# A change to a kernel

A Trainium2 kernel in raw Bass. Each change is traced through the code before it is run; then its result is given, and at the end why.

## The inputs

From the reference program:

~~~python
kernel_name = 'mk_gnn_preln_d2_gnn_r32_069f83'
~~~

The reference program's inputs, by name, type and shape:

~~~text
x: float32 [3125, 256]
src: int32 [50000]
dst: int32 [50000]
edge_type_16: int32 [50000]
edge_weight1: float32 [50000, 1]
L0_gnn_W_pool: float32 [256, 256]
L0_gnn_b_pool: float32 [256]
L0_gnn_W_self: float32 [256, 256]
L0_gnn_b_self: float32 [256]
L0_gnn_W_neigh: float32 [256, 256]
L0_gnn_b_neigh: float32 [256]
L1_gnn_task_embedding: float32 [256]
L1_gnn_edge_emb: float32 [16, 256]
L1_gnn_msg_W: float32 [256, 256]
L1_gnn_msg_b: float32 [256]
L1_gnn_att_W1: float32 [1024, 256]
L1_gnn_att_b1: float32 [256]
L1_gnn_att_W2: float32 [256, 1]
L1_gnn_att_b2: float32 [1]
L1_gnn_edge_scale: float32 []
L1_gnn_ma_W1: float32 [256, 512]
L1_gnn_ma_b1: float32 [512]
L1_gnn_ma_W2: float32 [512, 512]
L1_gnn_ma_b2: float32 [512]
L1_gnn_up_W1: float32 [512, 256]
L1_gnn_up_b1: float32 [256]
L1_gnn_up_W2: float32 [256, 256]
L1_gnn_up_b2: float32 [256]
L1_gnn_ua_W1: float32 [256, 512]
L1_gnn_ua_b1: float32 [512]
L1_gnn_ua_W2: float32 [512, 512]
L1_gnn_ua_b2: float32 [512]
L1_gnn_ln_g: float32 [256]
L1_gnn_ln_b: float32 [256]
~~~

## The kernel

This version passes the check below. Parts that the changes do not touch are left out, as marked.

~~~python
import concourse.bass as bass
from concourse import mybir
from contextlib import ExitStack
from itertools import count
def gnn_two_layers(nc, A, out):
    fp32, bf16, i32 = mybir.dt.float32, mybir.dt.bfloat16, mybir.dt.int32
    ALU, ACT, AX = mybir.AluOpType, mybir.ActivationFunctionType, mybir.AxisListType
    P = 128
    N, D = A["x"].shape
    E = A["src"].shape[0]
    TY = A["L1_gnn_edge_emb"].shape[0]
    WIN = P - TY
    NT = -(-N // WIN)
    LAST = N - (NT - 1) * WIN
    GN = 4
    NG = NT // GN
    assert NG * GN == NT and D == 2 * P
    ROW = 512
    ER = -(-E // ROW)
    EL = E - (ER - 1) * ROW
    BLK = 32
    FLD = 5
    NB = ER * ROW // BLK
    SG = 4
    RB = P // BLK
    SLOTS = (E + NT * (BLK - 1 + P - 1)) // P
    NGR = -(-SLOTS // SG)
    SLOTS = NGR * SG
    assert NGR % 2 == 1 and NGR % 3 == 2 and NGR <= P
    RC = -(-SLOTS * RB // P)
    NPAD = 4000.0
    NEG = 3.0e38
    GW = SG * P
    CH = -(-E // P)
    CL = E - (P - 1) * CH
    BJ = 8
    NBJ = -(-CH // BJ)
    HJ = 8
    NHJ = -(-CH // HJ)
    GJ = 4
    NGJ = -(-CH // GJ)
    assert 0 < CL <= CH
    hist_d = nc.dram_tensor("hist_d", [P * CH + 1, D], fp32, kind="Internal").ap()
    link_d = nc.dram_tensor("link_d", [P], fp32, kind="Internal").ap()
    blocks_d = nc.dram_tensor("blocks_d", [NB + 1, FLD * BLK], fp32, kind="Internal").ap()
    want_d = nc.dram_tensor("want_d", [RC * P], i32, kind="Internal").ap()
    rec_d = nc.dram_tensor("rec_d", [RC * P, FLD * BLK], fp32, kind="Internal").ap()
    win_d = nc.dram_tensor("win_d", [SLOTS], i32, kind="Internal").ap()
    node_row_d = nc.dram_tensor("node_row_d", [SLOTS * P], bf16, kind="Internal").ap()
    type_row_d = nc.dram_tensor("type_row_d", [SLOTS * P], bf16, kind="Internal").ap()
    hp_d = nc.dram_tensor("hp_d", [NT * WIN, D], fp32, kind="Internal").ap()
    ph_d = nc.dram_tensor("ph_d", [NT * WIN, 2 * D], fp32, kind="Internal").ap()
    def bc(ap2, m):
        p, n = ap2.shape
        return ap2.rearrange("p (a n) -> p a n", a=1).to_broadcast([p, m, n])
    def bi(ap2, m):
        p, n = ap2.shape
        return ap2.rearrange("p (n a) -> p n a", a=1).to_broadcast([p, n, m])
    def prow(ap1, p):
        return ap1.rearrange("(a n) -> a n", a=1).to_broadcast([p, ap1.shape[0]])
    top = ExitStack()
    with top:
        def sbt(name, shape, dt, ctx=top):
            return ctx.enter_context(nc.sbuf_tensor(name, shape, dt))
        ps = top.enter_context(nc.psum_tensor("ps", [P, 8 * 512], fp32))
# ... lines 66 to 87 left out
        def bank(b, n=1):
            return ps[:, b * 512:(b + n) * 512]
# ... lines 90 to 108 left out
        with b1:
            def s(name, shape, dt):
                return sbt(name, shape, dt, b1)
            def s2(name, shape, dt, n=2):
                return [sbt(f"{name}{r}", shape, dt, b1) for r in range(n)]
            def sem(name):
                first_sems.append(nc.alloc_semaphore(name))
                return first_sems[-1]
# ... lines 117 to 156 left out
            def tiles(i):
                return range(i * GN, (i + 1) * GN)
# ... lines 159 to 169 left out
            def x_parts(i):
                return 16 if i < NG - 1 else 48
# ... lines 172 to 204 left out
                def root(i):
                    eng.wait_ge(var_ready, i + 1)
                    eng.activation(sd[:, i * GN:(i + 1) * GN], ve[:, i * GN:(i + 1) * GN], ACT.Sqrt).then_inc(sd_ready, 1)
# ... lines 208 to 230 left out
            def _(eng):
                eng.memset(ident[:, :], 0.0).then_inc(id_set, 1)
                eng.wait_ge(id_set, 1)
                eng.affine_select(out=ident[:, :], in_=ident[:, :], compare_op=ALU.not_equal, fill=1.0,
                                  base=0, pattern=[[-1, P]], channel_multiplier=1).then_inc(id_set, 1)
                eng.iota(io_i[:, :], [[1, P]], base=0, channel_multiplier=0).then_inc(io_set, 1)
                eng.iota(pc_i[:, :], [[0, 1]], base=0, channel_multiplier=1).then_inc(io_set, 1)
# ... lines 238 to 320 left out
        def has(g):
            return not isinstance(g, int) or 0 <= g < NGR
        def wait(eng, sem, n):
            if not isinstance(n, int) or n > 0:
                eng.wait_ge(sem, n)
# ... lines 326 to 336 left out
        def windows(eng, g):
            n = next(load_no)
            regs = [eng.alloc_register(name=f"win{n}_{k}") for k in range(SG)]
            eng.load(regs, wins[0:1, bass.ds(g * SG, SG)])
            return [eng.snap(r, donate=True, min_val=0, max_val=NT) for r in regs]
        b2 = ExitStack()
        with b2:
            def s(name, shape, dt):
                return sbt(name, shape, dt, b2)
            def s2(name, shape, dt, n=2):
                return [sbt(f"{name}{r}", shape, dt, b2) for r in range(n)]
            second_sems = []
            def sem2(name):
                second_sems.append(nc.alloc_semaphore(name))
                return second_sems[-1]
            RINGG = 6
            RINGH = 2
# ... lines 354 to 405 left out
            cum = s("cum", [NGR, NT], fp32)
            wf = s("wf", [NGR, SG], fp32)
            w_i = s("w_i", [NGR, SG], i32)
            w0 = s("w0", [NGR, SG], fp32)
            cp = s("cp", [NGR, SG], fp32)
            sb0 = s("sb0", [NGR, SG], fp32)
            wantf = s("wantf", [NGR, SG * RB], fp32)
            want_i = s("want_i", [NGR, SG * RB], i32)
            want_pad = s("want_pad", [1, RC * P - SLOTS * RB], i32)
            want = s("want", [P, RC], i32)
            per = SG * RB * FLD * BLK
            recs = acc[:, 0:RC * FLD * BLK]
            nat = acc[0:NGR, 2560:2560 + per]
            nat4 = nat.rearrange("p (b f e) -> p b f e", f=FLD, e=BLK)
            prev = s("prev", [NGR, 1], fp32)
            dsts = acc[0:NGR, 5120:5120 + GW + 1]
            flds = acc[:, 0:FLD * GW]
            flds3 = flds[0:NGR, :].rearrange("p (f e) -> p f e", f=FLD)
            row_n, row_t = (acc[0:NGR, c:c + GW // 2].bitcast(bf16) for c in (5640, 5640 + GW // 2))
            v1 = s("v1", [P, 8], fp32)
            v3 = s("v3", [P, 2], fp32)
            c1 = s("c1", [P, 2], fp32)
            maw1, maw2, uaw1, uaw2 = (acc[:, a * D:b * D] for a, b in ((0, 4), (4, 12), (12, 16), (16, 24)))
            vw, ubB, taskB, c1B, embT = (up[:, a:b] for a, b in ((0, 512), (512, 736), (736, 768), (768, 800), (800, 832)))
            ab1, emb, rsb, rres = (up[0:TY, a:a + D] for a in (1024, 1280, 1536, 1792))
            rres2 = up[0:TY, 2048:2304]
            upb1 = up[0:WIN, 2304:2560]
            msgw, msgwT = (up[:, a * D:b * D] for a, b in ((24, 26), (26, 28)))
            prep = sem2("prep")
            got = [sem2(f"got{r}") for r in range(RINGG)]
            gw_ready = sem2("gw_ready")
            stepped = sem2("stepped")
            saved = [sem2(f"saved{r}") for r in range(RINGH)]
            hot_made = sem2("hot_made")
            hot_used = sem2("hot_used")
            cnt_taken = sem2("cnt_taken")
            ends_in = sem2("ends_in")
            ends_out = sem2("ends_out")
            tied_ready = sem2("tied_ready")
            link_set = sem2("link_set")
            link_out = sem2("link_out")
            link_in = sem2("link_in")
            turned = sem2("turned")
            ran = sem2("ran")
            unturned = sem2("unturned")
            carried = sem2("carried")
            ngot = [sem2(f"ngot{r}") for r in range(2)]
            chosen = sem2("chosen")
            merged = sem2("merged")
            n_turned = sem2("n_turned")
            n_put = sem2("n_put")
            io_set2 = sem2("io_set2")
            w_in = sem2("w_in")
            b_in = sem2("b_in")
            bsum_ready = sem2("bsum_ready")
            wT_ps = sem2("wT_ps2")
            wT_ready = sem2("wT_ready2")
            t_ready = sem2("t_ready2")
            hT_ready = sem2("hT_ready2")
            mm_ready = sem2("mm_ready2")
            x_added = sem2("x_added")
            pads_set = sem2("pads_set2")
            edges_in = sem2("edges_in")
            blk_ready = sem2("blk_ready")
            blk_out = sem2("blk_out")
            cnt_ready = sem2("cnt_ready")
            starts_ready = sem2("starts_ready")
            want_ready = sem2("want_ready")
            want_out = sem2("want_out")
            want_in = sem2("want_in")
            recs_in = sem2("recs_in")
            recs_out = sem2("recs_out")
            nat_in = sem2("nat_in")
            rows_ready = sem2("rows_ready")
            rows_out = sem2("rows_out")
            flds_ready = sem2("flds_ready")
            cols_ready = sem2("cols_ready")
            cols_taken = sem2("cols_taken")
            task_in = sem2("task_in")
            params_in = sem2("params_in")
            vec_ready = sem2("vec_ready")
            vec_taken = sem2("vec_taken")
            gain_ready = sem2("gain_ready")
            rows_in = sem2("rows_in")
            late_in = sem2("late_in")
            attw_in = sem2("attw_in")
            tps = sem2("tps")
            tv = sem2("tv")
            T_TASK, T_EMB, T_VW, T_MC = range(1, 5)
            block = b2.enter_context(nc.Block())
            X0, XS = 6, 5
            B0, BS = 48, 6
            J_NAT, J_CNT, J_FLD = 9, 15, 130
            J_VEC = 240
            def state_at(j):
                return hist[j // HJ % RINGH][:, j % HJ * D:(j % HJ + 1) * D]
            def row_at(j):
                return gath[j // GJ % RINGG][:, j % GJ * D:(j % GJ + 1) * D]
            def in_batch(q):
                return min(BJ, CH - q * BJ)
            def cols_in(eng, t, name, sem):
                with nc.allow_non_contiguous_dma(reason="vectors of a few hundred elements as columns"):
                    eng.dma_start(t, A[name].rearrange("(k p) -> p k", p=P)).then_inc(sem, 16)
            def rows_of(eng, t, name, sem):
                eng.dma_start(t.rearrange("p (k n) -> p k n", n=A[name].shape[1]),
                              A[name].rearrange("(k p) n -> p k n", p=P)).then_inc(sem, 16)
            @block.sync
            def _(eng):
                for n, name in ((1, "L0_gnn_W_self"), (2, "L0_gnn_W_neigh")):
                    eng.dma_start(wraw[:, n * 2 * D:(n + 1) * 2 * D].rearrange("p (o i) -> p o i", o=2),
                                  A[name].rearrange("(o p) i -> p o i", p=P)).then_inc(w_in, 16)
                for n, name in enumerate(("L0_gnn_b_self", "L0_gnn_b_neigh")):
                    eng.dma_start(brow[:, n * D:(n + 1) * D], prow(A[name], 1)).then_inc(b_in, 16)
                eng.wait_ge(pads_set, 1)
                main = ER // 16 * 16
                for f, name, skip in ((1, "dst", 0), (3, "dst", 1), (0, "src", 0), (2, "edge_type_16", 0)):
                    to = nat_ii[:, f * ROW:(f + 1) * ROW]
                    eng.dma_start(to[0:main, :], A[name][skip:skip + main * ROW].rearrange("(p e) -> p e", e=ROW)).then_inc(edges_in, 16)
                    for r in range(main, ER):
                        n = min(ROW, E - skip - r * ROW)
                        eng.dma_start(to[r:r + 1, 0:n], A[name][skip + r * ROW:skip + r * ROW + n].rearrange("(p e) -> p e", p=1)).then_inc(edges_in, 16)
                w1 = A["edge_weight1"].rearrange("e o -> (e o)")
                eng.dma_start(nat_w[0:main, :], w1[0:main * ROW].rearrange("(p e) -> p e", e=ROW)).then_inc(edges_in, 16)
                for r in range(main, ER):
                    n = min(ROW, E - r * ROW)
                    eng.dma_start(nat_w[r:r + 1, 0:n], w1[r * ROW:r * ROW + n].rearrange("(p e) -> p e", p=1)).then_inc(edges_in, 16)
                eng.wait_ge(link_set, 1)
                eng.dma_start(link_d.rearrange("(p o) -> p o", o=1), edge[:, 6:7]).then_inc(link_out, 16)
                eng.dma_start(hist_d[P * CH:P * CH + 1, :], zrow[:, :]).then_inc(link_out, 16)
                for t, name in ((task, "L1_gnn_task_embedding"), (mab1, "L1_gnn_ma_b1"), (mab2, "L1_gnn_ma_b2"),
                                (uab1, "L1_gnn_ua_b1"), (uab2, "L1_gnn_ua_b2"), (msgb, "L1_gnn_msg_b")):
                    cols_in(eng, t, name, task_in)
                for q in range(NHJ):
                    j0, j1 = q * HJ, min(CH, (q + 1) * HJ)
                    eng.wait_ge(stepped, j1)
                    eng.dma_start(hist_d[0:P * CH, :].rearrange("(p j) f -> p (j f)", p=P)[:, j0 * D:j1 * D],
                                  hist[q % RINGH][:, 0:(j1 - j0) * D]).then_inc(saved[q % RINGH], 16)
                    if q == 2:
                        eng.wait_ge(link_out, 32)
                        eng.dma_start(link[:, :], prow(link_d, P)).then_inc(link_in, 16)
                        rows_of(eng, attw[:, :], "L1_gnn_att_W1", attw_in)
                        rows_of(eng, upw1[:, :], "L1_gnn_up_W1", attw_in)
                    if q == 3:
                        eng.wait_ge(blk_ready, 2)
                        eng.dma_start(blocks_d[0:NB, :].rearrange("(p b) f -> p (b f)", p=ER), blk).then_inc(blk_out, 16)
                        eng.dma_start(blocks_d[NB:NB + 1, :], padb[:, :]).then_inc(blk_out, 16)
                    if q == 8:
                        eng.wait_ge(want_ready, 1)
                        eng.dma_start(want_d[0:SLOTS * RB].rearrange("(p c) -> p c", p=NGR), want_i[:, :]).then_inc(want_out, 16)
                        eng.dma_start(want_d[SLOTS * RB:RC * P].rearrange("(p c) -> p c", p=1), want_pad[:, :]).then_inc(want_out, 16)
                        eng.dma_start(win_d.rearrange("(p c) -> p c", p=NGR), w_i[:, :]).then_inc(want_out, 16)
                    if q == 9:
                        eng.wait_ge(want_out, 48)
                        with nc.allow_non_contiguous_dma(reason="a small table of indices turned over"):
                            eng.dma_start(want[:, :], want_d.rearrange("(c p) -> p c", p=P)).then_inc(want_in, 16)
                        eng.dma_start(wins[:, :], win_d.rearrange("(a c) -> a c", a=1)).then_inc(want_in, 16)
                    if q == 10:
                        eng.wait_ge(x_added, NG)
                        eng.dma_start(emb, A["L1_gnn_edge_emb"]).then_inc(params_in, 16)
                        rows_of(eng, msgw, "L1_gnn_msg_W", params_in)
                        eng.dma_start(ab1, prow(A["L1_gnn_att_b1"], TY)).then_inc(rows_in, 16)
                        eng.dma_start(upb1, prow(A["L1_gnn_up_b1"], WIN)).then_inc(rows_in, 16)
                    if q == 12:
                        rows_of(eng, upw2[:, :], "L1_gnn_up_W2", late_in)
                        eng.dma_start(w2b[:, :], prow(A["L1_gnn_att_W2"].rearrange("d o -> (d o)"), P)).then_inc(late_in, 16)
                        eng.dma_start(b2c[:, :], prow(A["L1_gnn_att_b2"], P)).then_inc(late_in, 16)
                        eng.dma_start(esc[:, :], prow(A["L1_gnn_edge_scale"], P)).then_inc(late_in, 16)
                    if q == 14:
                        eng.wait_ge(recs_in, 16 * RC)
                        eng.dma_start(rec_d.rearrange("(c p) f -> p c f", p=P),
                                      recs.rearrange("p (c f) -> p c f", c=RC)).then_inc(recs_out, 16)
                    if q == 15:
                        eng.wait_ge(recs_out, 16)
                        eng.dma_start(nat, rec_d[0:SLOTS * RB, :].rearrange("(g b) f -> g (b f)", g=NGR)).then_inc(nat_in, 16)
                        flat = rec_d.rearrange("r f -> (r f)")
                        first = (SG * RB - 1) * FLD * BLK + 1 * BLK + BLK - 1
                        with nc.allow_non_contiguous_dma(reason="one element of each group"):
                            eng.dma_start(prev[1:NGR, :],
                                          flat[0:(NGR - 1) * per].rearrange("(g c) -> g c", c=per)[:, first:first + 1])\
                               .then_inc(nat_in, 16)
                    if q == 20:
                        eng.wait_ge(rows_ready, 2)
                        for d, t in ((node_row_d, row_n), (type_row_d, row_t)):
                            eng.dma_start(d.rearrange("(g e) -> g e", g=NGR), t).then_inc(rows_out, 16)
                    if q == 24:
                        eng.wait_ge(cols_taken, FLD)
                        eng.wait_ge(rows_out, 32)
                        for t, name in ((maw1, "L1_gnn_ma_W1"), (uaw1, "L1_gnn_ua_W1"), (maw2, "L1_gnn_ma_W2"), (uaw2, "L1_gnn_ua_W2")):
                            rows_of(eng, t, name, task_in)
                eng.wait_ge(late_in, 64)
            @block.gpsimd
            def _(eng):
                numbers = sorted(old.num for old in first_sems)
                assert numbers == list(range(numbers[0], numbers[-1] + 1))
                eng.sem_clear(range(numbers[0], numbers[-1] + 1))
                for q in range(NGJ):
                    if q >= RINGG:
                        eng.wait_ge(stepped, (q - RINGG + 1) * GJ)
                    for j in range(q * GJ, min(CH, (q + 1) * GJ)):
                        eng.indirect_dma_start(row_at(j), None, hp_d[:, :],
                                               bass.IndirectOffsetOnAxis(ap=chain_src[:, j:j + 1], axis=0)).then_inc(got[q % RINGG], 16)
                    if q == 0:
                        eng.iota(j_i[:, :], [[1, SG]], base=0, channel_multiplier=SG).then_inc(io_set2, 1)
                        eng.iota(r_i[:, :], [[0, SG], [1, RB]], base=0, channel_multiplier=0).then_inc(io_set2, 1)
                    if q == 29:
                        eng.wait_ge(want_in, 32)
                        eng.wait_ge(blk_out, 32)
                        for c in range(RC):
                            eng.indirect_dma_start(recs[:, c * FLD * BLK:(c + 1) * FLD * BLK], None, blocks_d[:, :],
                                                   bass.IndirectOffsetOnAxis(ap=want[:, c:c + 1], axis=0)).then_inc(recs_in, 16)
                for r in range(RINGH):
                    eng.wait_ge(saved[r], 16 * len(range(r, NHJ, RINGH)))
                eng.wait_ge(link_out, 32)
                eng.wait_ge(ends_out, 1)
                for i in range(NG):
                    if i >= 2:
                        eng.wait_ge(n_turned, i - 1)
                    for k in range(GN):
                        t = i * GN + k
                        eng.indirect_dma_start(ngb[i % 2][:, k * D:(k + 1) * D], None, hist_d[:, :],
                                               bass.IndirectOffsetOnAxis(ap=end_i[:, t:t + 1], axis=0)).then_inc(ngot[i % 2], 16)
            @block.scalar
            def _(eng):
                def first_layer(n, b1s):
                    eng.wait_ge(vec_ready, n + 1)
                    for f in range(4):
                        ins = eng.activation(v1[:, n * 4 + f:n * 4 + f + 1], bank(4 + n)[:, f:f + 1], ACT.Gelu, bias=b1s[:, f:f + 1])
                    ins.then_inc(vec_taken, 1)
                def second_layer(n, b2s):
                    eng.wait_ge(vec_ready, 3 + n)
                    for f in range(4):
                        ins = eng.activation(v2[:, n * 4 + f:n * 4 + f + 1], bank(6 + n)[:, f:f + 1], ACT.Identity, bias=b2s[:, f:f + 1])
                    ins.then_inc(vec_taken, 1)
                    eng.wait_ge(vec_taken, 3 + n)
                    eng.activation(gain[:, 2 * n:2 * n + 2], v2[:, 4 * n:4 * n + 2], ACT.Tanh).then_inc(gain_ready, 1)
                for j in range(CH):
                    q = j // GJ
                    if j % GJ == 0:
                        eng.wait_ge(got[q % RINGG], (q // RINGG) * (16 * GJ) + 16 * min(GJ, CH - q * GJ))
                    eng.activation(row_at(j), row_at(j), ACT.Copy, scale=chain_w[:, j:j + 1]).then_inc(gw_ready, 1)
                    if j == 3:
                        for n, w in enumerate((wsT, wn)):
                            eng.wait_ge(wT_ps, n + 1)
                            eng.activation(w[:, :], bank(n), ACT.Copy).then_inc(wT_ready, 1)
                    if j >= X0 and (j - X0) % XS == 0 and (j - X0) // XS < NG:
                        i = (j - X0) // XS
                        eng.wait_ge(t_ready, i + 1)
                        if i >= 2:
                            eng.wait_ge(mm_ready, i - 1)
                        src = bank(4, 2).rearrange("p (k c) -> p k c", k=GN)[:, :, 0:2 * WIN]
                        eng.activation(hT[i % 2][:, :].rearrange("p (k c) -> p k c", k=GN), src, ACT.Copy).then_inc(hT_ready, 1)
                    if j == J_VEC:
                        first_layer(0, mab1)
                    if j == J_VEC + 2:
                        first_layer(1, uab1)
                    if j == J_VEC + 6:
                        second_layer(0, mab2)
                    if j == J_VEC + 8:
                        second_layer(1, uab2)
                eng.wait_ge(unturned, 1)
                eng.activation(carry[:, :], bank(5)[:, 0:D], ACT.Copy).then_inc(carried, 1)
                for i in range(NG):
                    eng.wait_ge(n_turned, i + 1)
                    eng.activation(acc[:, i * GN * ACW0:(i + 1) * GN * ACW0].rearrange("p (k c) -> p k c", k=GN),
                                   bank(4 + 2 * (i % 2), 2).rearrange("p (k c) -> p k c", k=GN)[:, :, 0:ACW0], ACT.Copy).then_inc(n_put, 1)
            @block.tensor
            def _(eng):
                eng.wait_ge(w_in, 32)
                for n in range(2):
                    for kin in range(2):
                        for o in range(2):
                            ins = eng.transpose(bank(n)[:, kin * D + o * P:kin * D + o * P + P],
                                                wraw[:, ((n + 1) * 2 + o) * D + kin * P:((n + 1) * 2 + o) * D + kin * P + P], ident[:, :])
                    ins.then_inc(wT_ps, 1)
                for i in range(NG):
                    if i >= 1:
                        eng.wait_ge(hT_ready, i)
                    for k in range(GN):
                        for hf in range(2):
                            at = (i * GN + k) * D + hf * P
                            ins = eng.transpose(bank(4, 2)[:, k * 256 + hf * WIN:k * 256 + (hf + 1) * WIN],
                                                up[0:WIN, at:at + P], ident[0:WIN, 0:WIN])
                    ins.then_inc(t_ready, 1)
                    if i == 0:
                        eng.wait_ge(wT_ready, 1)
                        eng.wait_ge(bsum_ready, 1)
                    else:
                        eng.wait_ge(x_added, i)
                    eng.wait_ge(hT_ready, i + 1)
                    for k in range(GN):
                        at = bank(6, 2)[0:WIN, k * D:(k + 1) * D]
                        for hf in range(2):
                            eng.matmul(at, hT[i % 2][:, (k * 2 + hf) * WIN:(k * 2 + hf + 1) * WIN],
                                       wsT[:, hf * D:(hf + 1) * D], start=hf == 0, stop=False)
                        ins = eng.matmul(at, ones[0:1, 0:WIN], brow[:, 2 * D:3 * D], start=False, stop=True)
# ... lines 701 to 703 left out
                def product(b, w, v, k_of):
                    for f in range(4):
                        for k in range(k_of):
                            ins = eng.matmul(bank(b)[:, f:f + 1], w[:, k * 2 * D + f * P:k * 2 * D + f * P + P],
                                             v[:, k:k + 1], start=k == 0, stop=k == k_of - 1)
                    ins.then_inc(vec_ready, 1)
# ... lines 710 to 754 left out
                def turn_fields():
                    eng.wait_ge(flds_ready, 1)
                    for f, b in enumerate((0, 1, 3, 4, 5)):
                        for k in range(SG):
                            ins = eng.transpose(bank(b)[:, k * NGR:(k + 1) * NGR],
                                                flds[0:NGR, f * GW + k * P:f * GW + (k + 1) * P], ident[0:NGR, 0:NGR])
                        ins.then_inc(cols_ready, 1)
                for q in range(NBJ):
                    j = B0 + q * BS
                    if j - BS < J_FLD + 4 <= j:
                        turn_fields()
                    if j - BS < J_FLD + 40 <= j:
                        eng.wait_ge(cols_taken, FLD)
                        turn_weights()
                    if j - BS < J_VEC <= j:
                        task_products()
                    if j - BS < J_VEC + 20 <= j:
                        type_rows()
                    if j - BS < J_VEC + 24 <= j:
                        message_weights()
                    if j - BS < J_VEC + 36 <= j:
                        type_messages()
                    eng.wait_ge(hot_made, q + 1)
# ... lines 778 to 819 left out
            def _(eng):
                step = count(1)
                def after(ins):
                    ins.then_inc(prep, 1)
                    eng.wait_ge(prep, next(step))
# ... lines 825 to 844 left out
                def chain(j):
                    if j % HJ == 0 and j // HJ >= RINGH:
                        q = j // HJ
                        eng.wait_ge(saved[q % RINGH], 16 * (q // RINGH))
# ... lines 849 to 867 left out
                def sum_biases():
                    eng.wait_ge(b_in, 32)
                    eng.tensor_tensor(brow[:, 2 * D:3 * D], brow[:, 0:D], brow[:, D:2 * D], ALU.add).then_inc(bsum_ready, 1)
# ... lines 871 to 890 left out
                def fields():
                    eng.wait_ge(edges_in, 16 * 15)
                    ni = nat_ii[:, :].rearrange("p (f e) -> p f e", f=4)
                    def be(ap):
                        return ap.rearrange("p (b e) -> p b e", e=BLK)
                    eng.tensor_copy(nat_f[:, 0:ROW], ni[:, 1, :])
                    after(eng.tensor_copy(nat_f[:, ROW:2 * ROW], ni[:, 3, :]))
                    after(eng.tensor_tensor(same, nat_f[:, 0:ROW], nat_f[:, ROW:2 * ROW], ALU.is_equal))
                    eng.tensor_copy(blk4[:, :, 0, :], be(ni[:, 0, :]))
                    eng.tensor_copy(blk4[:, :, 1, :], be(nat_f[:, 0:ROW]))
                    eng.tensor_copy(blk4[:, :, 2, :], be(ni[:, 2, :]))
                    eng.tensor_copy(blk4[:, :, 3, :], be(nat_w))
                    eng.scalar_tensor_tensor(out=blk4[:, :, 4, :], in0=be(same), scalar=-2 * NPAD, in1=be(nat_f[:, 0:ROW]),
                                             op0=ALU.mult, op1=ALU.add).then_inc(blk_ready, 1)
                def count_window(w):
                    if w > 1:
                        eng.wait_ge(cnt_ready, w - 1)
                    eng.tensor_scalar(junk[0:ER, :], nat_f[:, 0:ROW], float(w * WIN), 0.0,
                                      ALU.is_lt, ALU.add, accum_out=cnt[:, w:w + 1]).then_inc(cnt_ready, 1)
                def slots(part):
                    if part == 0:
                        eng.wait_ge(io_set2, 2)
                        eng.tensor_copy(jf[:, :], j_i[:, :])
                        after(eng.tensor_copy(rf[:, :], r_i[:, :]))
                        eng.wait_ge(starts_ready, 1)
                        after(eng.tensor_copy(s_f[:, :], bank(3)[0:NGR, 0:NT + 1]))
                        after(eng.tensor_copy(s_i[:, :], s_f[:, :]))
                        after(eng.tensor_scalar(fb_i[:, :], s_i[:, :], BLK.bit_length() - 1, None, ALU.arith_shift_right))
                        after(eng.tensor_copy(fb[:, :], fb_i[:, :]))
                    if part == 1:
                        after(eng.scalar_tensor_tensor(out=nsl[:, :], in0=fb[:, 0:NT], scalar=float(-BLK), in1=s_f[:, 1:NT + 1],
                                                       op0=ALU.mult, op1=ALU.add))
                        after(eng.tensor_scalar(nsl_i[:, :], nsl[:, :], float(P - 1), None, ALU.add))
                        after(eng.tensor_scalar(nsl_i[:, :], nsl_i[:, :], P.bit_length() - 1, None, ALU.arith_shift_right))
                        after(eng.tensor_copy(nsl[:, :], nsl_i[:, :]))
                        after(eng.tensor_tensor_scan(cum[:, :], nsl[:, :], zero[:, :], 0.0, ALU.add, ALU.add))
                    if part == 2:
                        for k in range(SG):
                            eng.tensor_scalar(junk[0:NGR, k * NT:(k + 1) * NT], cum[:, :], jf[:, k:k + 1], 0.0, ALU.is_le, ALU.add,
                                              accum_out=wf[:, k:k + 1])
                            ins = eng.scalar_tensor_tensor(out=junk[0:NGR, 128 + k * NT:128 + (k + 1) * NT], in0=cum[:, :],
                                                           scalar=jf[:, k:k + 1], in1=nsl[:, :], op0=ALU.is_le, op1=ALU.mult,
                                                           accum_out=cp[:, k:k + 1])
                        after(ins)
                    if part == 3:
                        for k in range(SG):
                            ins = eng.scalar_tensor_tensor(out=junk[0:NGR, 256 + k * (NT + 1):256 + (k + 1) * (NT + 1)], in0=iof[0:NGR, 0:NT + 1],
                                                           scalar=wf[:, k:k + 1], in1=fb[:, :], op0=ALU.is_equal, op1=ALU.mult,
                                                           accum_out=sb0[:, k:k + 1])
                        eng.tensor_scalar(w0[:, :], wf[:, :], float(WIN), None, ALU.mult)
                        eng.tensor_copy(w_i[:, :], wf[:, :])
                        after(eng.tensor_tensor(cp[:, :], jf[:, :], cp[:, :], ALU.subtract))
                        after(eng.scalar_tensor_tensor(out=sb0[:, :], in0=cp[:, :], scalar=float(RB), in1=sb0[:, :],
                                                       op0=ALU.mult, op1=ALU.add))
                        after(eng.tensor_tensor(wantf[:, :].rearrange("p (k r) -> p k r", k=SG), bi(sb0[:, :], RB),
                                                rf[:, :].rearrange("p (k r) -> p k r", k=SG), ALU.add))
                        eng.tensor_scalar(want_i[:, :], wantf[:, :], float(NB), None, ALU.min).then_inc(want_ready, 1)
                w0b = bi(w0[:, :], P)
                def slot_fields(part):
                    e4 = flds3[:, 4, :]
                    if part == 0:
                        eng.wait_ge(nat_in, 32)
                        eng.tensor_copy(dsts[:, 0:1], prev[:, :])
                        eng.tensor_copy(dsts[:, 1:GW + 1].rearrange("p (b e) -> p b e", e=BLK), nat4[:, :, 1, :])
                        eng.tensor_copy(flds3[:, 0, :].rearrange("p (b e) -> p b e", e=BLK), nat4[:, :, 0, :])
                    if part == 1:
                        for f in (2, 3):
                            ins = eng.tensor_copy(flds3[:, f, :].rearrange("p (b e) -> p b e", e=BLK), nat4[:, :, f, :])
                        after(ins)
                    if part == 2:
                        eng.tensor_tensor(flds3[:, 1, :].rearrange("p (k e) -> p k e", k=SG),
                                          dsts[:, 1:GW + 1].rearrange("p (k e) -> p k e", k=SG), w0b, ALU.subtract)
                        after(eng.tensor_copy(e4.rearrange("p (b e) -> p b e", e=BLK), nat4[:, :, 4, :]))
                    if part == 3:
                        e4k = e4.rearrange("p (k e) -> p k e", k=SG)
                        eng.tensor_tensor(e4k, e4k, w0b, ALU.subtract).then_inc(flds_ready, 1)
                        eng.tensor_copy(row_n, flds3[:, 1, :]).then_inc(rows_ready, 1)
                        eng.tensor_copy(row_t, flds3[:, 2, :]).then_inc(rows_ready, 1)
                def take_field(f):
                    eng.wait_ge(cols_ready, f + 1)
                    src = bank((0, 1, 3, 4, 5)[f])[:, 0:SG * NGR].rearrange("p (k g) -> p g k", k=SG)
                    if f == 0:
                        eng.tensor_copy(srcs[:, :].rearrange("p (g k) -> p g k", k=SG), src).then_inc(cols_taken, 1)
                    else:
                        at = {3: 0, 4: 1, 2: 2, 1: 3}[f]
                        eng.tensor_copy(edgef4[:, :, at, :], src).then_inc(cols_taken, 1)
                def batch(q):
                    n, r = in_batch(q), q % 2
                    if q >= 2:
                        eng.wait_ge(hot_used, q - 1)
                    jj = slice(q * BJ, q * BJ + n)
                    eng.tensor_tensor(node_hot[r][:, 0:n * WIN].rearrange("p (k c) -> p k c", k=n), bc(iob[:, 0:WIN], n),
                                      bi(node_b[:, jj], WIN), ALU.is_equal)
                    eng.tensor_tensor(win_hot[r][:, 0:n * NT].rearrange("p (k c) -> p k c", k=n), bc(iob[:, 0:NT], n),
                                      bi(win_b[:, jj], NT), ALU.is_equal).then_inc(hot_made, 1)
                def weights(part):
                    if part == 0:
                        eng.wait_ge(tps, 1)
                        eng.wait_ge(task_in, 16 * 10)
                        for k in range(2):
                            eng.tensor_copy(taskB[:, k * TY:(k + 1) * TY], task[:, k:k + 1].to_broadcast([P, TY]))
                        eng.tensor_copy(msgwT, bank(1))
                        eng.tensor_copy(embT, bank(0)[:, 0:2 * TY]).then_inc(tv, 2)
                    if part == 1:
                        eng.wait_ge(gain_ready, 2)
                        after(eng.tensor_scalar(gain[:, :], gain[:, :], 0.5, 1.0, ALU.mult, ALU.add))
                        eng.tensor_tensor(v3[:, :], gain[:, 0:2], gain[:, 2:4], ALU.mult)
                        eng.tensor_tensor(c1[:, :], msgb, gain[:, 0:2], ALU.mult)
                        for k in range(2):
                            ins = eng.tensor_copy(ubB[:, k * WIN:(k + 1) * WIN], v2[:, 6 + k:7 + k].to_broadcast([P, WIN]))
                        after(ins)
                        after(eng.tensor_tensor(c1[:, :], c1[:, :], v2[:, 2:4], ALU.add))
                        after(eng.tensor_tensor(c1[:, :], c1[:, :], gain[:, 2:4], ALU.mult))
                        for k in range(2):
                            ins = eng.tensor_copy(c1B[:, k * TY:(k + 1) * TY], c1[:, k:k + 1].to_broadcast([P, TY]))
                        for k in range(2):
                            ins = eng.tensor_scalar(vw[:, k * D:(k + 1) * D], upw1[:, (2 + k) * D:(3 + k) * D], v3[:, k:k + 1], None, ALU.mult)
                        ins.then_inc(tv, 1)
                    if part == 2:
                        eng.wait_ge(rows_in, 32)
                        eng.wait_ge(tps, 2)
                        after(eng.tensor_tensor(rsb, bank(3)[0:TY, 0:D], ab1, ALU.add))
                        after(eng.tensor_copy(rpart[:, 0:D], rsb))
                        after(eng.tensor_tensor(rres, rsb, rpart[:, 0:D], ALU.subtract))
                    if part == 3:
                        after(eng.tensor_copy(rpart[:, D:2 * D], rres))
                        after(eng.tensor_tensor(rres2, rres, rpart[:, D:2 * D], ALU.subtract))
                        after(eng.tensor_copy(rpart[:, 2 * D:3 * D], rres2))
                    if part == 4:
                        eng.wait_ge(tps, 4)
                        eng.tensor_tensor(c2[:, :], bank(6)[0:WIN, 0:D], upb1, ALU.add)
                        eng.tensor_copy(mc[:, :], bank(7)).then_inc(tv, 1)
                    if part == 5:
                        eng.wait_ge(tps, 5)
                        eng.tensor_copy(em[:, :], bank(5)[0:TY, 0:D])
                def tie():
                    first = slice(0, 1)
                    eng.tensor_scalar(tied_b[:, :], iof[:, 0:WIN], low[:, first], None, ALU.is_equal)
                    after(eng.tensor_scalar(tied_w[:, :], iof[:, 0:NT], edge[:, 9:10], edge[:, 8:9], ALU.is_equal, ALU.mult))
                def ends(part):
                    if part == 0:
                        eng.wait_ge(hot_used, NBJ)
                        eng.tensor_copy(cnt_n[:, :], bank(2)[0:WIN, 0:NT]).then_inc(cnt_taken, 1)
                    if part == 1:
                        eng.wait_ge(ends_in, 1)
                        eng.tensor_scalar(keep[:, :], bank(3)[0:WIN, 0:NT], -1.0, NEG, ALU.add, ALU.mult)
                        after(eng.tensor_copy(end_t[:, :], bank(1)[0:WIN, 0:NT]))
                        after(eng.tensor_tensor_scan(end_f[:, :], end_t[:, :], end_0[:, :], 0.0, ALU.add, ALU.add))
                        after(eng.tensor_tensor(end_f[:, :], end_f[:, :], end_t[:, :], ALU.subtract))
                        after(eng.tensor_tensor(end_f[:, :], bank(0)[0:WIN, 0:NT], end_f[:, :], ALU.add))
                    if part == 2:
                        eng.tensor_scalar(end_z[:, :], cnt_n[:, :], 0.0, None, ALU.is_equal)
                        after(eng.tensor_scalar(end_t[:, :], end_f[:, :], -1.0, float(P * CH + 1), ALU.mult, ALU.add))
                        after(eng.tensor_tensor(end_t[:, :], end_t[:, :], end_z[:, :], ALU.mult))
                        after(eng.scalar_tensor_tensor(out=end_f[:, :], in0=end_f[:, :], scalar=-1.0, in1=end_t[:, :],
                                                       op0=ALU.add, op1=ALU.add))
                        eng.tensor_copy(end_i[:, :], end_f[:, :]).then_inc(ends_out, 1)
                set_pads()
                for j in range(CH):
                    chain(j)
                    if j == 1:
                        sum_biases()
                    if 2 <= j < 7:
                        split_nodes(j - 2)
                    if j == 7:
                        tie()
                    if j == J_NAT:
                        fields()
                    if J_CNT <= j < J_CNT + NT:
                        count_window(j - J_CNT + 1)
                    if j >= X0 + 3 and (j - X0 - 3) % XS == 0 and (j - X0 - 3) // XS < NG:
                        i = (j - X0 - 3) // XS
                        eng.wait_ge(mm_ready, i + 1)
                        xg = x[:, i * GN * D:(i + 1) * GN * D]
                        eng.tensor_tensor(xg, bank(6, 2)[0:WIN, :], xg, ALU.add).then_inc(x_added, 1)
                    if j - J_CNT - NT - 3 in range(4):
                        slots(j - J_CNT - NT - 3)
                    if j - J_FLD in range(4):
                        slot_fields(j - J_FLD)
                    if j - J_FLD - 20 in range(FLD):
                        take_field(j - J_FLD - 20)
                    if j == J_VEC:
                        weights(0)
                    if j == J_VEC + 16:
                        weights(1)
                    if j - J_VEC - 28 in range(3):
                        weights(j - J_VEC - 26)
                    if j == J_VEC + 50:
                        weights(5)
                    if j >= B0 and (j - B0) % BS == 0 and (j - B0) // BS < NBJ:
                        batch((j - B0) // BS)
                    if j - B0 - NBJ * BS - 4 in (0, 8, 9):
                        ends((0, 8, 9).index(j - B0 - NBJ * BS - 4))
                    if j - B0 - NBJ * BS in range(NT):
                        t = j - B0 - NBJ * BS
                        ins = eng.tensor_scalar(tied[:, t * WIN:(t + 1) * WIN], tied_b[:, :], tied_w[:, t:t + 1], None, ALU.mult)
                        ins.then_inc(tied_ready, 1)
                eng.wait_ge(link_in, 16)
                eng.wait_ge(turned, 1)
                for hf in range(2):
                    o = hf * (P + 1)
                    eng.tensor_tensor_scan(run[:, o + 1:o + P + 1], link[:, :], bank(4)[:, hf * P:(hf + 1) * P], -NEG,
                                           ALU.add, ALU.max).then_inc(ran, 1)
                for i in range(NG):
                    eng.wait_ge(ngot[i % 2], (i // 2 + 1) * (16 * GN))
                    eng.wait_ge(chosen, i + 1)
                    for k in range(GN):
                        t = i * GN + k
                        nk = ngb[i % 2][:, k * D:(k + 1) * D]
                        ins = eng.scalar_tensor_tensor(out=nk, in0=bank(2 * (i % 2), 2)[0:WIN, k * D:(k + 1) * D],
                                                       scalar=keep[:, t:t + 1], in1=nk, op0=ALU.add, op1=ALU.max)
                    ins.then_inc(merged, 1)
                eng.wait_ge(tied_ready, NT)
            for old in first_sems:
                nc.release_semaphore(old)
        chains.close()
        qw = sbt("qw", [P, (NT + 1) * 3 * D], bf16)
        qw3 = qw[:, :].rearrange("p (w c) -> p w c", w=NT + 1)
        def has_tiles(i):
            return not isinstance(i, int) or 0 <= i < NG
        def over_tiles(eng, step, lag=1, ahead=0):
            step(0)
            with eng.Fori(0, NG - 1 - ahead) as i:
                step(i + 1)
            for i in range(NG - ahead, NG + lag):
                step(i)
        b3 = ExitStack()
        with b3:
            def s(name, shape, dt):
                return sbt(name, shape, dt, b3)
            def sem(name):
                return b3.enter_context(nc.semaphore(name))
            st = s("st_b", [WIN, GN * 6], fp32)
            mv = s("mv_b", [WIN, GN * 2], fp32)
            ve = s("ve_b", [WIN, GN], fp32)
            sd = s("sd_b", [WIN, GN], fp32)
            rs = s("rs_b", [WIN, GN], fp32)
            nb = s("nb_b", [WIN, GN], fp32)
            h = s("h_b", [WIN, GN * D], fp32)
            pb = s("pb", [WIN, GN * D], fp32)
            hT = s("hT_b", [P, GN * 2 * WIN], fp32)
            nT = s("nT", [P, GN * ACW0], fp32)
            qr = s("qr", [WIN, GN * D], fp32)
            st3 = st[:, :].rearrange("p (k c) -> p k c", k=GN)
            mv3 = mv[:, :].rearrange("p (k c) -> p k c", k=GN)
            zeros = s("zeros", [P, GN * ACW0], fp32)
            zeroed = sem("zeroed_b")
            nt_ready = sem("nt_ready")
            n_ready = sem("n_ready")
            x1_ready = sem("x1_ready")
            types_in = sem("types_in")
            bn = sem("bn_b")
            var_ready = sem("var_ready_b")
            sd_ready = sem("sd_ready_b")
            rs_ready = sem("rs_ready_b")
            nb_ready = sem("nb_ready_b")
            h_ready = sem("h_ready_b")
            t_ready = sem("t_ready_b")
            hT_ready = sem("hT_ready_b")
            pqu_ready = sem("pqu_ready")
            p_out = sem("p_out")
            q_hi = sem("q_hi")
            u_out = sem("u_out")
            q_res = sem("q_res")
            q_mid = sem("q_mid")
            q_res2 = sem("q_res2")
            q_low = sem("q_low")
# ... lines 1158 to 1297 left out
        with b4:
            RING = 6
            def ring4(name, shape, dt, n=RING):
                return [sbt(f"{name}{r}", shape, dt, b4) for r in range(n)]
            def sem4(name):
                return b4.enter_context(nc.semaphore(name))
# ... lines 1304 to 1330 left out
            def _(eng):
                def step(g, r, n):
                    wait(eng, hot_ready, g - 1)
                    key_r = key[r % 2]
                    eng.dma_start(key_r[0:WIN, :], prow(node_row_d[bass.ds(g * GW, GW)], WIN)).then_inc(key_in[r % 2], 16)
                    eng.dma_start(key_r[WIN:P, :], prow(type_row_d[bass.ds(g * GW, GW)], TY)).then_inc(key_in[r % 2], 16)
                over_groups(eng, step, RING, 0, back=6)
# ... lines 1338 to 1347 left out
            def z_of(r):
                return gath[r][:, :].rearrange("p (k d) -> p k d", k=SG)[:, :, 0:D]
# ... lines 1350 to 1377 left out
            def _(eng):
                def step(g, r, n):
                    if has(g):
# ... lines 1381 to 1384 left out
                        for k in range(SG):
                            to = bank(2 * (r % 2), 2)[:, k * D:(k + 1) * D]
                            for part in range(3):
                                ins = eng.matmul(to, hot[r % 2][:, k * P:(k + 1) * P],
                                           qw[:, bass.ds(w[k] * (3 * D) + part * D, D)], start=part == 0,
                                           stop=part == 2 and k >= 2)
                            if k < 2:
                                ins = eng.matmul(to, ident[:, :], gath[r][:, k * 2 * D:k * 2 * D + D], start=False, stop=True)
# ... lines 1393 to 1414 left out
                def match_keys(g, r):
                    eng.wait_ge(key_in[r], (g - r) * 16 + 32 if isinstance(g, int) else g * 16 + (32 - r * 16))
                    eng.tensor_scalar(hot[r][:, :], key[r][:, :], pcol[:, 0:1], None, ALU.is_equal).then_inc(hot_ready, 1)
# ... lines 1418 to 1451 left out
        with b5:
            def s(name, shape, dt):
                return sbt(name, shape, dt, b5)
            def sem(name):
                return b5.enter_context(nc.semaphore(name))
# ... lines 1457 to 1505 left out
                def load(i):
                    wait(eng, y_ready, i)
                    eng.sem_inc(hop_s, 1)
                    eng.dma_start(h1[:, :].rearrange("p (k d) -> p k d", k=GN),
                                  ph_d[bass.ds(i * (GN * WIN), GN * WIN), D:2 * D].rearrange("(k p) d -> p k d", p=WIN))\
                       .then_inc(h1_in, 16)
                over_tiles(eng, load, 0)
                def store(i):
                    eng.wait_ge(out_ready, i + 1)
                    eng.sem_inc(hop_s, 1)
                    eng.dma_start(out[bass.ds(i * (GN * WIN), GN * WIN), :].rearrange("(k p) d -> p k d", p=WIN),
                                  x3[:, bass.ds(i * GN, GN), :]).then_inc(stored, 16)
# ... lines 1518 to 1528 left out
                def add_c2(i):
                    ug = up[0:WIN, bass.ds(i * (GN * D), GN * D)].rearrange("p (k d) -> p k d", k=GN)
                    eng.tensor_tensor(ug, ug, bc(c2[:, :], GN), ALU.add).then_inc(uc_ready, 1)
# ... lines 1532 to 1578 left out
                def sums_of(i):
                    wait(eng, b_ready, i)
                    eng.sem_inc(hop_a, 1)
                    eng.activation(sums[:, :], acc[:, bass.ds(i * (GN * ACW1), GN * ACW1)], ACT.Copy).then_inc(sums_at, 1)
# ... lines 1583 to 1668 left out
_OUTS = [((3125, 256), 'float32')]
def kernel(**inputs):
# ... lines 1671 to 1676 left out
    for name in inputs:
        a = _np.ascontiguousarray(inputs[name])
        arrays[f"in_{name}_dram"] = a
        args[name] = nc.dram_tensor(f"in_{name}_dram", a.shape, _mybir.dt.from_np(a.dtype), kind="ExternalInput").ap()
    outs = []
    for i, (shape, dtype) in enumerate(_OUTS):
        dt = _mybir.dt.from_np(_np.dtype(dtype))
        outs.append(nc.dram_tensor(f"out_{i}_dram", shape, dt, kind="ExternalOutput").ap())
# ... lines 1685 to 1688 left out
~~~

## The check

Each version is built for the chip and then run in the instruction-level simulator with its race detector on. The run must end, and the outputs must be finite and agree with the reference within bounds. A version can fail by a data race, a semaphore race, a deadlock, NaN or inf, wrong values, a read of memory that it has not written, or a refusal by the build. The simulator fills memory that was never written with NaN and refuses most reads of bytes that still belong to an earlier tile.

## Change 1, to the kernel above

~~~diff
--- before.py
+++ after.py
@@ -493,10 +493,10 @@
             tv = sem2("tv")
             T_TASK, T_EMB, T_VW, T_MC = range(1, 5)
             block = b2.enter_context(nc.Block())
-            X0, XS = 6, 5
+            X0, XS = 6, 11
             B0, BS = 48, 6
-            J_NAT, J_CNT, J_FLD = 9, 15, 130
-            J_VEC = 240
+            J_NAT, J_CNT, J_FLD = 9, 15, 190
+            J_VEC = 268
             def state_at(j):
                 return hist[j // HJ % RINGH][:, j % HJ * D:(j % HJ + 1) * D]
             def row_at(j):
@@ -559,7 +559,7 @@
                         with nc.allow_non_contiguous_dma(reason="a small table of indices turned over"):
                             eng.dma_start(want[:, :], want_d.rearrange("(c p) -> p c", p=P)).then_inc(want_in, 16)
                         eng.dma_start(wins[:, :], win_d.rearrange("(a c) -> a c", a=1)).then_inc(want_in, 16)
-                    if q == 10:
+                    if q == 13:
                         eng.wait_ge(x_added, NG)
                         eng.dma_start(emb, A["L1_gnn_edge_emb"]).then_inc(params_in, 16)
                         rows_of(eng, msgw, "L1_gnn_msg_W", params_in)
@@ -570,11 +570,11 @@
                         eng.dma_start(w2b[:, :], prow(A["L1_gnn_att_W2"].rearrange("d o -> (d o)"), P)).then_inc(late_in, 16)
                         eng.dma_start(b2c[:, :], prow(A["L1_gnn_att_b2"], P)).then_inc(late_in, 16)
                         eng.dma_start(esc[:, :], prow(A["L1_gnn_edge_scale"], P)).then_inc(late_in, 16)
-                    if q == 14:
+                    if q == 16:
                         eng.wait_ge(recs_in, 16 * RC)
                         eng.dma_start(rec_d.rearrange("(c p) f -> p c f", p=P),
                                       recs.rearrange("p (c f) -> p c f", c=RC)).then_inc(recs_out, 16)
-                    if q == 15:
+                    if q == 17:
                         eng.wait_ge(recs_out, 16)
                         eng.dma_start(nat, rec_d[0:SLOTS * RB, :].rearrange("(g b) f -> g (b f)", g=NGR)).then_inc(nat_in, 16)
                         flat = rec_d.rearrange("r f -> (r f)")
@@ -583,11 +583,11 @@
                             eng.dma_start(prev[1:NGR, :],
                                           flat[0:(NGR - 1) * per].rearrange("(g c) -> g c", c=per)[:, first:first + 1])\
                                .then_inc(nat_in, 16)
-                    if q == 20:
+                    if q == 25:
                         eng.wait_ge(rows_ready, 2)
                         for d, t in ((node_row_d, row_n), (type_row_d, row_t)):
                             eng.dma_start(d.rearrange("(g e) -> g e", g=NGR), t).then_inc(rows_out, 16)
-                    if q == 24:
+                    if q == 28:
                         eng.wait_ge(cols_taken, FLD)
                         eng.wait_ge(rows_out, 32)
                         for t, name in ((maw1, "L1_gnn_ma_W1"), (uaw1, "L1_gnn_ua_W1"), (maw2, "L1_gnn_ma_W2"), (uaw2, "L1_gnn_ua_W2")):
@@ -1058,8 +1058,8 @@
                         fields()
                     if J_CNT <= j < J_CNT + NT:
                         count_window(j - J_CNT + 1)
-                    if j >= X0 + 3 and (j - X0 - 3) % XS == 0 and (j - X0 - 3) // XS < NG:
-                        i = (j - X0 - 3) // XS
+                    if j >= X0 + 10 and (j - X0 - 10) % XS == 0 and (j - X0 - 10) // XS < NG:
+                        i = (j - X0 - 10) // XS
                         eng.wait_ge(mm_ready, i + 1)
                         xg = x[:, i * GN * D:(i + 1) * GN * D]
                         eng.tensor_tensor(xg, bank(6, 2)[0:WIN, :], xg, ALU.add).then_inc(x_added, 1)
~~~

### Trace

**Step 1. Hunks in order.**
- Constants: XS 5→11, J_FLD 130→190, J_VEC 240→268. These move scalar's copies of `bank(4, 2)` into `hT`, vector's field work, the tensor points that use J_FLD and J_VEC, and the scalar and vector parameter steps. X0=6, B0=48, BS=6, J_CNT=15 stay.
- Sync, q 10→13: the `x_added` wait and the loads of `emb`, `msgw`, `ab1`, `upb1` into `up`.
- Sync, q 14→16: `recs` (in `acc`) to `rec_d`.
- Sync, q 15→17: `rec_d` to `nat` and `prev`.
- Sync, q 20→25: `row_n`, `row_t` to DRAM.
- Sync, q 24→28: task weights into `acc`.
- Vector: the add of `bank(6, 2)` to `x`, with `x_added`, goes from j=X0+3+XS·i to j=X0+10+XS·i.

**Step 2. Sizes.** The output has 3125 rows of 256. With TY=16 (suggested by `edge_type_16`), WIN=112, NT=28, NG=7, and `NG * GN == NT` holds. The wait `edges_in, 16 * 15` means 5·(1+rest)=15, so ER leaves remainder 2 modulo 16. E near 50000 gives ER=98, CH=391, NBJ=49, NGR=107, SLOTS=428, RC=14, which meets the NGR assertions. E is inferred.

**Step 3. New places of the tile steps.**
- Scalar makes `hT_ready` i+1 at j=6+11i: 6, 17, 28, 39, 50, 61, 72.
- Vector makes `x_added` i+1 at j=16+11i: 16, 27, 38, 49, 60, 71, 82.
- Before the change vector did so at j=9+5i: 9, 14, 19, 24, 29, 34, 39, all below B0=48.

Vector still runs `batch(0)` at j=48, `batch(1)` at 54, `batch(2)` at 60, `batch(3)` at 66. The tile adds now overlap the batches.

**Step 4. Does tensor accept that overlap?** Its program is one stream. It first runs `for i in range(NG)`, and for i≥1 each trip has `eng.wait_ge(x_added, i)` before the matmuls into `bank(6, 2)`. After that loop come the helper definitions, then `for q in range(NBJ)` with `eng.wait_ge(hot_made, q + 1)`. No batch is consumed through this loop until trip i=6 has passed `x_added` ≥ 6.
- First trip, i=0: needs `wT_ready`, `bsum_ready` (vector j=1) and `hT_ready` 1. It passes.
- Middle trip, i=3: needs `x_added` 3, given at vector j=38. It passes if vector gets there.
- Last trip, i=6: needs `x_added` 6, given at vector j=71.

**Step 5. Can vector reach j=71?** At j=60 the order in its body is: `chain(60)`, then the tile add for i=4 (making `x_added` 5), then `batch(2)`. In `batch`, `if q >= 2: eng.wait_ge(hot_used, q - 1)`, so vector stands at `hot_used` ≥ 1. That semaphore reports that tensor has consumed the one-hot buffers of batch 0. Its increments are not printed: they lie in the partly hidden tensor body. Consuming a batch must follow `hot_made`, whose only printed tensor wait heads the q loop.

Values at the stop: `x_added`=5, `hot_made`=2. Tensor passes i=5 with `x_added` ≥ 5 and `hT_ready` ≥ 6. Scalar can supply the latter at j=61, since its printed loop waits on the gathers and not on vector's batches; the gather ring of RINGG=6 groups of 4 rows runs up to 24 steps ahead. Tensor then transposes tile 6 and waits for `x_added` ≥ 6. Vector would give this only at j=71, behind `batch(2)`. Tensor waits on vector and vector on tensor. The next question is whether a wait closes even earlier.

**Step 6. The slot step at j=46.** `slots(0)` runs when j−15−28−3=0, that is j=46, and has `eng.wait_ge(starts_ready, 1)` before it copies `bank(3)`. Only a matrix product over `cnt` would plausibly fill that bank, so tensor must signal it. The line is hidden (701 to 703 or 710 to 754). If it stands after the tile loop, vector stops at j=46 with `x_added`=3, while tensor waits for 4 at i=4, which comes at j=49. That is the same cycle, met sooner. If it stands within the tile loop, step 5 remains. Neither position releases `batch(2)`.

**Step 7. Could the two hidden parts rescue it?** Lines 701 to 703 are three lines at the end of the tile loop; `mm_ready` must be signalled there or nearby for the printed vector wait `mm_ready, i + 1`. Batch matmuls would have to be interleaved there to break the cycle, yet the printed q loop starts at 0 and waits for `hot_made` ≥ 1 upward, which places batch 0 after the tile loop. The helpers in 710 to 754 are defined after it as well.

**Step 8. Sync moves, briefly.**
- q=13 waits `stepped` ≥ 112, after j=82 would have given `x_added` 7. The order would be sound.
- The `recs` store at q=16 waits `recs_in`. The gather sits at gpsimd q=29, which needs `stepped` ≥ (29−6+1)·4=96, and `want_in`, `blk_out` from sync q=9 and q=3. This is met before `stepped` 136.
- `nat` at q=17 needs `stepped` ≥ 144, while `slot_fields(0)` waits `nat_in` ≥ 32 at j=190. No cycle there.
- Rows at q=25 need `stepped` ≥ 208; `rows_ready` 2 comes at j=193.
- Weights at q=28 need `stepped` ≥ 232; `take_field` ends at j=214, and the scalar and vector parameter steps start at 268 or later.

These hunks are consistent with one another. `B0` and `J_CNT` were not moved with the tile steps.

**Step 9. Weighing.** Vector halts at j=46 or at the latest j=60 on every schedule, because both sides are in-order streams and the missing increment lies later in the other stream. `saved`, `got` and all later steps then starve. The forecast is a deadlock between vector (`hot_used`, or `starts_ready` earlier) and tensor (`x_added`). The residual doubt is the hidden tensor lines.

Verdict before the run: it deadlocks (chance of passing: 4 in 100).

### Result

The version deadlocked.

~~~text
DeadlockException: Deadlock detected!
simulate(): machine quiescent with 9 timeline(s) still parked — deadlock:
  Core 0: PE waits for DVE, DVE waits for PE.
  The program has branches, so an instruction said to be still to come may never run.
  Core 0: PE is stuck at I-2741 (EventSemaphore, just before kernel.py:698): x_added (Sem169) is 3 and must be >= 4. DVE I-3782 (TensorTensor, kernel.py:1065) would add 1, but comes 26 instructions after I-3742, where DVE is stuck; 3 more instructions would add to it.
  Core 0: DVE is stuck at I-3742 (TensorCopy, kernel.py:916): starts_ready (Sem175) is 0 and must be >= 1. PE I-2801 (Matmult, kernel.py:703) would add 1, but comes 55 instructions after I-2741, where PE is stuck.
  Core 0: PL is stuck at I-889 (RegisterMove, just before kernel.py:605): stepped (Sem138) is 47 and must be >= 48. DVE I-3752 (TensorScalarPtr, kernel.py:852) would add 1, but comes 5 instructions after I-3742, where DVE is stuck; 343 more instructions would add to it.
  Core 0: SP is stuck at I-549 (DMACopy, kernel.py:541): stepped (Sem138) is 47 and must be >= 48. DVE I-3752 (TensorScalarPtr, kernel.py:852) would add 1, but comes 5 instructions after I-3742, where DVE is stuck; 343 more instructions would add to it.
  Core 0: ACT is stuck at I-2172 (EventSemaphore, just before kernel.py:656): t_ready2 (Sem166) is 5 and must be >= 6.
~~~

## Trying a fix

Step 6 found this first cycle: DVE waits in `slots(0)`, j=46, for `starts_ready` 1, while PE holds `x_added` 3 against 4, due at j=49. Step 5's cycle at `batch(2)` lies behind it. Both steps must follow `x_added` 6 at j=71, so `slots` and `B0` move.

~~~diff
--- before.py
+++ after.py
@@ -495,5 +495,5 @@
             block = b2.enter_context(nc.Block())
             X0, XS = 6, 11
-            B0, BS = 48, 6
+            B0, BS = 60, 6
             J_NAT, J_CNT, J_FLD = 9, 15, 190
             J_VEC = 268
@@ -1064,6 +1064,6 @@
                         xg = x[:, i * GN * D:(i + 1) * GN * D]
                         eng.tensor_tensor(xg, bank(6, 2)[0:WIN, :], xg, ALU.add).then_inc(x_added, 1)
-                    if j - J_CNT - NT - 3 in range(4):
-                        slots(j - J_CNT - NT - 3)
+                    if j - J_CNT - NT - 29 in range(4):
+                        slots(j - J_CNT - NT - 29)
                     if j - J_FLD in range(4):
                         slot_fields(j - J_FLD)
~~~

`slots` runs at j=72 to 75 and `batch(2)` at 72, both after `x_added` 6. `want_ready` at 75 precedes the `saved` wait at 88. The last `tied` step is 381, below CH=391. The multiple of 6 keeps batch phases. The risk is left-out batch code writing `bank(3)` before `slots(0)` reads it, though `turn_fields` using that bank amid the batches makes this unlikely. Chance of passing: 84 in 100.

The patched version passed the check.

The pass confirms both moves together. No run tested the `B0` hunk alone, or ran the patched version on a chip. That `slots` needs `x_added` 6 follows from the failing run's message: the `starts_ready` matmul, at left-out line 703, comes 55 instructions after the stop at trip i=4, and the printed matmuls and transposes left in the tile loop are only 52. That `batch(2)` needs it rests on the `hot_used` increments, which are left out. The patch cures the fault and keeps the change's spacing. It gives up early starts: `slots` comes 26 steps later and the batches 12, and `tied` ends at 381, nine steps before the last.

## Why change 1 failed

Two engines with in-order streams stop for good when each waits for an increment that lies behind the other's stop. Before the change, the last addition at j=39 came ahead of both `slots(0)` and `batch(2)`. The rule comes from the code's in-order waits; the Trainium skill's hang-debugging page names an unsatisfiable set of semaphore waits as a cause of hangs, so a chip would hang too.

The trace in hindsight. Step 6 decided it: it placed the stop at j=46 and tensor's at i=4. It rested on the left-out `starts_ready` line; the message settles that doubt, since the increment lies behind tensor's stop. Step 2's inferred CH=391 is confirmed: 47 increments done, one next and 343 more. Step 7 also leaned on left-out lines, and it wrongly put all of lines 701 to 703 in every trip of the tile loop. The message gives line 703 one increment of `starts_ready` with none to follow, 55 instructions past the stop, which is after the last trip's printed matmuls. Step 5's cycle at `batch(2)` was never reached in the failing run; the patched version lacks it, since `batch(2)` comes at j=72, after the addition at j=71.

To carry over. When a change spreads one engine's periodic work over more steps, list every wait placed among those steps and check that the partner's increment does not lie behind the work now delayed. Then check that a consumer waiting for a step moved later does not hold back work that this step, or one before it on the same engine, needs.
